# A change to a kernel

A Trainium2 kernel in Tile. Each change is traced through the code before it is run; then its result is given, and at the end why.

## The inputs

The reference program's inputs, by name, type and shape:

~~~text
x: float32 [6250, 256]
src: int32 [206250]
dst: int32 [206250]
L0_gnn_W: float32 [256, 64]
L0_gnn_Wl: float32 [4, 64]
L0_gnn_Wr: float32 [4, 64]
L0_gnn_b: float32 [64]
L0_mix_t: float32 [4]
L0_mix_w_qkv: float32 [256, 384]
L0_mix_mem_kv: float32 [2, 4, 32, 4]
L0_mix_w_out: float32 [128, 256]
L0_mix_b_out: float32 [256]
L0_mix_g_out: float32 [256]
L0_mix_g_pre: float32 [256]
L0_ffn_router_w: float32 [8, 256]
L0_ffn_w1: float32 [8, 256, 256]
L0_ffn_b1: float32 [8, 256]
L0_ffn_w2: float32 [8, 256, 256]
L0_ffn_b2: float32 [8, 256]
~~~

## The kernel

This version passes the check below. Parts that the changes do not touch are left out, as marked.

~~~python
from contextlib import ExitStack
import concourse.bass as bass
import concourse.tile as tile
from concourse import mybir
from concourse._compat import with_exitstack
from concourse.masks import make_identity
F32 = mybir.dt.float32
F16 = mybir.dt.float16
BF16 = mybir.dt.bfloat16
I32 = mybir.dt.int32
AF = mybir.ActivationFunctionType
OP = mybir.AluOpType
AX = mybir.AxisListType
PSUM = bass.MemoryType.PSUM
P = 128
GT = 4
U = 2
CB = 16
BW = 2 * CB
OWN = 4097
PB = 16
CPT = 35
CW = 36
S = 4
SN = P // S
GC = 12
CELLS = ((1, 11), (0, 11), (0, 12), (0, 12))
# ... lines 28 to 50 left out
):
    nc = tc.nc
    N, D = x.shape
    (NE,) = src.shape
    FO = gnn_W.shape[1]
    H = gnn_Wl.shape[0]
    HF = H * FO
    _, MH, DH, NM = mem_kv.shape
    HID = MH * DH
    NX, _, FF = w1.shape
    DC = D // P
    FC = FF // P
    assert D == HF == 2 * P and HID == P
    NT = -(-N // P)
    NPAD = NT * P
    last = N - (NT - 1) * P
    EC = -(-NE // P)
    e_full, e_rest = divmod(NE, P)
    NBT = -(-EC // CB)
    NST = -(-EC // BW)
    NQ = -(-NT // U)
    NB = NQ + NQ % 2
    BB = min(CB, 512 // NB)
    assert BW % BB == 0 and U == 2
    mean = NE * last / N
    CPL = min(CPT, -(-int(mean + 4 * mean ** 0.5) // P))
    TW = H + FO + 1
    VW = HF + H
    CS = CPT // S
    assert CS * S <= CPT and CS * (S - 1) - 1 + GC == CPT
    KW = 2 * HID + 1
    O_TAB = 3 * HID
    O_EL = O_TAB + H + FO
    PW = O_EL + H
    assert NPAD > N and PW <= 512 and last > 0
    groups = [(t0, min(GT, NT - t0)) for t0 in range(0, NT, GT)]
    sizes, rest = [], NT
# ... lines 88 to 90 left out
            rest -= n
    sizes = [GT] * (rest // GT) + ([rest % GT] if rest % GT else []) + sizes
    blocks = [(sum(sizes[:i]), n) for i, n in enumerate(sizes)]
    cp = ctx.enter_context(tc.tile_pool(name="const", bufs=1))
    ident = cp.tile([P, P], F32, name="ident")
    make_identity(nc, ident)
    identb = cp.tile([P, P], BF16, name="identb")
    nc.vector.tensor_copy(identb, ident)
    iota_i = cp.tile([P, P], I32, name="iota_i")
    nc.gpsimd.iota(iota_i, pattern=[[1, P]], base=0, channel_multiplier=0)
    iota_f = cp.tile([P, P], F32, name="iota_f")
    nc.vector.tensor_copy(iota_f, iota_i)
    iota_b = cp.tile([P, P], BF16, name="iota_b")
    nc.vector.tensor_copy(iota_b, iota_i)
    iota_h = cp.tile([P, P], F16, name="iota_h")
    nc.vector.tensor_copy(iota_h, iota_i)
    piota_i = cp.tile([P, 1], I32, name="piota_i")
    nc.gpsimd.iota(piota_i, pattern=[[0, 1]], base=0, channel_multiplier=1)
    piota = cp.tile([P, 1], F32, name="piota")
    nc.vector.tensor_copy(piota, piota_i)
    ones = cp.tile([P, P], F32, name="ones")
    nc.vector.memset(ones, 1.0)
    eps_t = cp.tile([P, 1], F32, name="eps_t")
    nc.vector.memset(eps_t, 1e-5)
    stats = cp.tile([P, NT, 2], F32, name="stats")
    rstd = cp.tile([P, NT], F32, name="rstd")
    el = cp.tile([P, NT, H], F32, name="el")
    elw = cp.tile([P, NT, S, 3, H], BF16, name="elw")
    nc.gpsimd.memset(elw, 0.0)
    grid = cp.tile([P, NQ, NBT, 2, 2], F16, name="grid")
    ntot = cp.tile([NQ, NBT], F32, name="ntot")
    count = cp.tile([P, NQ, U, S], F32, name="count")
    quarter = cp.tile([P, U, S, NBT], F16, name="quarter")
    for u in range(U):
        for i in range(S):
            nc.gpsimd.memset(quarter[:, u, i], float((u + 1) * S + i))
    lack = cp.tile([P, GC, S, 2], F32, name="lack")
    for i in range(S):
        nc.gpsimd.memset(lack[:, :, i], float(P + SN * i))
    lo = cp.tile([P, U, 1 + CW], I32, name="lo")
    nc.gpsimd.memset(lo, 0)
    ones16 = cp.tile([P, P], F16, name="ones16")
    nc.vector.memset(ones16, 1.0)
    upto = cp.tile([P, P], F16, name="upto")
    nc.vector.tensor_scalar(upto, iota_f, piota, -1.0, op0=OP.is_le, op1=OP.mult)
    upto_own = cp.tile([P, P], F16, name="upto_own")
    nc.vector.tensor_scalar(upto_own, iota_f, piota, float(OWN), op0=OP.is_equal, op1=OP.mult)
    nc.vector.tensor_tensor(upto_own, upto_own, upto, op=OP.add)
    less_own = cp.tile([P, 1], F32, name="less_own")
    nc.vector.memset(less_own, -float(OWN))
    flag = cp.tile([1, 1], I32, name="flag")
    table = tc.dram_tile([NPAD, TW], F32, name="table")
    eltab = tc.dram_tile([NPAD, H], F32, name="eltab")
    base_y = tc.dram_tile([NPAD, D], F32, name="base_y")
    def load_rows(dst_tile, source, t0, n, rows):
        full = n if (t0 + n) * P <= rows else n - 1
        if full < n:
            nc.vector.memset(dst_tile[:, full, :], 0.0)
        if full:
            nc.sync.dma_start(
                out=dst_tile[:, :full, :],
                in_=source[t0 * P:(t0 + full) * P, :].rearrange("(t p) d -> p t d", p=P),
            )
        if full < n:
            r = rows - (t0 + full) * P
            nc.sync.dma_start(out=dst_tile[:r, full, :], in_=source[(t0 + full) * P:rows, :])
    def row_of(pool, source, n, name):
        t = pool.tile([P, n], F32, name=name)
        nc.scalar.dma_start(
            out=t, in_=bass.AP(tensor=source.tensor, offset=source.offset, ap=[[0, P], [1, n]])
        )
        return t
    def load_ids(pool, name, s_ap, pad):
        t_i = pool.tile([P, EC], I32, name=name)
        if e_rest:
            nc.vector.memset(t_i[:, EC - 1:EC], pad)
            nc.sync.dma_start(
                out=t_i[:e_rest, EC - 1:EC],
                in_=s_ap[e_full * P:NE].rearrange("(p o) -> p o", o=1),
            )
        nc.sync.dma_start(
            out=t_i[:, :e_full], in_=s_ap[:e_full * P].rearrange("(p c) -> p c", p=P)
        )
        return t_i
    def load_edges(pool):
        return load_ids(pool, "src_i", src, NB * U * P), load_ids(pool, "dst_i", dst, N)
    def pairs(ap):
        names = "abcd"[:len(ap.shape) - 2]
        spaced = " ".join(names)
        return ap.rearrange(f"p {spaced} (n two) -> p {spaced} n two", two=2)
    qx = ExitStack()
    qp = qx.enter_context(tc.tile_pool(name="mixq", bufs=1, side="right"))
    qw = qx.enter_context(tc.tile_pool(name="mixw", bufs=2, side="right"))
    kx = ExitStack()
    kp = kx.enter_context(tc.tile_pool(name="mixk", bufs=1, side="right"))
    mps_ctx = ExitStack()
    mps = mps_ctx.enter_context(tc.tile_pool(name="mixp", bufs=1, space=PSUM))
    sx = ExitStack()
    sp = sx.enter_context(tc.tile_pool(name="sort", bufs=1))
    sps = sx.enter_context(tc.tile_pool(name="sortp", bufs=1, space=PSUM))
    delta = sp.tile([NB, NB], F16, name="delta")
    nc.vector.tensor_scalar(delta, iota_f[:NB, :NB], piota[:NB], None, op0=OP.is_equal)
    starts = sp.tile([NB, BW // CB, CB, 2], F32, name="starts")
    nc.vector.memset(starts, 1.0)
    nc.vector.memset(starts[:, :, 0:1, 0:1], 0.0)
    one_none = sp.tile([P, 2], F16, name="one_none")
    nc.vector.memset(one_none, 0.0)
    nc.vector.memset(one_none[:, 0:1], 1.0)
    bid = sp.tile([P, EC, 2], F16, name="bid")
    va = sp.tile([P, EC, 2], F16, name="va")
    vb = sp.tile([P, EC, 2], F16, name="vb")
    with tc.tile_pool(name="ids", bufs=1) as lp:
        src_i, dst_i = load_edges(lp)
        t_i = lp.tile([P, EC], I32, name="t_i")
        t_i2 = lp.tile([P, EC], I32, name="t_i2")
        def twice(a):
            return a[:, :, None].to_broadcast([P, EC, 2])
        nc.vector.tensor_single_scalar(t_i, src_i, 8, op=OP.logical_shift_right)
        nc.vector.tensor_copy(bid, twice(t_i))
        nc.vector.tensor_single_scalar(t_i2, dst_i, 2, op=OP.logical_shift_right)
        nc.gpsimd.tensor_copy(va, twice(t_i2))
        nc.vector.tensor_scalar(
            dst_i, dst_i, 3, 9, op0=OP.bitwise_and, op1=OP.logical_shift_left
        )
        nc.vector.tensor_single_scalar(src_i, src_i, U * P - 1, op=OP.bitwise_and)
        nc.vector.scalar_tensor_tensor(
            t_i, src_i, float(P), dst_i, op0=OP.add, op1=OP.add
        )
        nc.gpsimd.tensor_copy(vb, twice(t_i))
    wcat = kp.tile([P, DC, PW], F32, name="wcat")
    nc.scalar.dma_start(out=wcat[:, :, :3 * HID], in_=w_qkv.rearrange("(c p) f -> p c f", p=P))
    nc.scalar.dma_start(
        out=wcat[:, :, O_TAB + H:O_EL], in_=gnn_W.rearrange("(c p) f -> p c f", p=P)
    )
    wlr = kp.tile([2 * H, FO], F32, name="wlr")
    nc.scalar.dma_start(out=wlr[:H, :], in_=gnn_Wr)
    nc.scalar.dma_start(out=wlr[H:, :], in_=gnn_Wl)
    gpre = kp.tile([P, DC], F32, name="gpre")
    nc.scalar.dma_start(
        out=gpre, in_=g_pre.rearrange("(c p) -> p c", p=P), allow_slow_non_contiguous=True
    )
    brow = row_of(qp, b_out, D, "brow")
    grow = row_of(qp, g_out, D, "grow")
    wo = kp.tile([P, D], F32, name="wo")
    nc.scalar.dma_start(out=wo, in_=w_out)
    mk = kp.tile([P, NM], F32, name="mk")
    nc.scalar.dma_start(out=mk, in_=mem_kv[0].rearrange("h d m -> (h d) m"))
    mv = kp.tile([P, NM], F32, name="mv")
    nc.scalar.dma_start(out=mv, in_=mem_kv[1].rearrange("h d m -> (h d) m"))
    lr_ps = mps.tile([FO, 2 * H], F32, name="tp")
    nc.tensor.transpose(lr_ps, wlr, ident[:2 * H, :2 * H])
    lrT = kp.tile([FO, 2 * H], F32, name="lrT")
    nc.scalar.copy(lrT, lr_ps)
    for c in range(DC):
        wt_ps = mps.tile([FO, P], F32, name="tp")
        nc.tensor.transpose(wt_ps, wcat[:, c, O_TAB + H:O_EL], ident)
        wT = qw.tile([FO, P], F32, name="wT")
        nc.scalar.copy(wT, wt_ps)
        wlr_ps = mps.tile([P, 2 * H], F32, name="pr")
        nc.tensor.matmul(wlr_ps, lhsT=wT, rhs=lrT, start=True, stop=True)
        nc.scalar.copy(wcat[:, c, O_TAB:O_TAB + H], wlr_ps[:, :H])
        nc.scalar.copy(wcat[:, c, O_EL:PW], wlr_ps[:, H:])
        nc.vector.tensor_scalar(
            wcat[:, c, :3 * HID], wcat[:, c, :3 * HID], gpre[:, c:c + 1], None, op0=OP.mult
        )
    q_all = qp.tile([P, NT, HID], F32, name="q_all")
    kv = kp.tile([P, NT, KW], F32, name="kv")
    nc.gpsimd.memset(kv[:, :, KW - 1:KW], 1.0)
    kmax = kp.tile([P, HID], F32, name="kmax")
    def xn_of():
        return qw.tile([P, D], F32, name="xn")
    def project(t0, n):
        xt = qw.tile([P, GT, D], F32, name="xt")
        load_rows(xt, x, t0, n, N)
        root = float(D) ** -0.5
        for j in range(n):
            nc.scalar.activation(
                xn_of(), xt[:, j, :], AF.Copy, scale=1.0 / D, accum_out=stats[:, t0 + j, 0:1]
            )
        mroot = qw.tile([P, GT], F32, name="mroot")
        nc.scalar.activation(mroot[:, :n], stats[:, t0:t0 + n, 0], AF.Copy, scale=-root)
        for j in range(n):
            nc.scalar.activation(
                xn_of(), xt[:, j, :], AF.Square, scale=root, bias=mroot[:, j:j + 1],
                accum_out=stats[:, t0 + j, 1:2],
            )
        var = stats[:, t0:t0 + n, 1]
        rs = rstd[:, t0:t0 + n]
        nc.scalar.activation(rs, var, AF.Sqrt, bias=eps_t)
        nc.vector.reciprocal(rs, rs)
        rn = qw.tile([P, GT], F32, name="rn")
        nc.scalar.activation(rn[:, :n], var, AF.Sqrt, scale=float(D))
        nc.vector.tensor_mul(rn[:, :n], rn[:, :n], rs)
        nc.vector.tensor_scalar_max(rn[:, :n], rn[:, :n], 1e-12)
        nc.vector.reciprocal(rn[:, :n], rn[:, :n])
        nc.vector.tensor_scalar_mul(rn[:, :n], rn[:, :n], float(D) ** 0.5)
        shift = qw.tile([P, GT], F32, name="shift")
        nc.vector.scalar_tensor_tensor(
            shift[:, :n], stats[:, t0:t0 + n, 0], -1.0, rs, op0=OP.mult, op1=OP.mult
        )
        tab = qw.tile([P, GT, TW - 1 + H], F32, name="tab")
        for j in range(n):
            t = t0 + j
            xn = xn_of()
            nc.scalar.activation(
                xn, xt[:, j, :], AF.Identity, bias=shift[:, j:j + 1], scale=rstd[:, t:t + 1]
            )
            xT_ps = mps.tile([P, DC, P], F32, name="tp")
            for c in range(DC):
                nc.tensor.transpose(xT_ps[:, c, :], xn[:, c * P:(c + 1) * P], ident)
            xT = qw.tile([P, DC, P], F32, name="xT")
            nc.scalar.copy(xT, xT_ps)
            pr = mps.tile([P, PW], F32, name="pr")
            for c in range(DC):
                nc.tensor.matmul(
                    pr, lhsT=xT[:, c, :], rhs=wcat[:, c, :], start=(c == 0), stop=(c == DC - 1)
                )
            nc.scalar.activation(q_all[:, t, :], pr[:, :HID], AF.Copy, scale=rn[:, j:j + 1])
            nc.scalar.activation(
                kv[:, t, :2 * HID], pr[:, HID:3 * HID], AF.Copy, scale=rn[:, j:j + 1]
            )
            nc.scalar.copy(tab[:, j, :], pr[:, O_TAB:PW])
        nc.gpsimd.tensor_copy(el[:, t0:t0 + n, :], tab[:, :n, TW - 1:])
        nc.gpsimd.memset(tab[:, :n, TW - 1:TW], 1.0)
        nc.sync.dma_start(
            out=table[t0 * P:(t0 + n) * P, :].rearrange("(t p) f -> p t f", p=P),
            in_=tab[:, :n, :TW],
        )
    sw_ctx = ExitStack()
    sw = sw_ctx.enter_context(tc.tile_pool(name="sortw", bufs=2))
    def flat(t):
        return t.rearrange("p a b -> p (a b)")
    def sort_batch(t):
        c0 = t * BW
        w = min(BW, EC - c0)
        cs = slice(c0, c0 + w)
        ends = [min(w, a + CB) for a in range(0, w, CB)]
        nb = len(ends)
        bs = slice(t * (BW // CB), t * (BW // CB) + nb)
        def two(a, n):
            return a[:, :, None, :].to_broadcast([a.shape[0], w, n, 2])
        def row(a, n):
            return pairs(a)[:, None].to_broadcast([a.shape[0], w, n, 2])
        ob = sw.tile([P, BW, NB], F16, name="ob")
# ... lines 335 to 338 left out
        n_ps = sps.tile([NB, BW, 2], F32, name="n_ps")
# ... lines 340 to 343 left out
        inc = sw.tile([NB, BW, 2], F16, name="inc")
        nc.vector.tensor_tensor_scan(
            flat(inc[:, :w]), starts.rearrange("q b c two -> q (b c two)")[:, :2 * w],
            flat(n_ps[:, :w]), 0.0, op0=OP.mult, op1=OP.add,
        )
        if w == BW:
# ... lines 350 to 356 left out
        ahead = sw.tile([NB, BW, NB], F16, name="ahead", bufs=1)
# ... lines 358 to 360 left out
        r_ps = sps.tile([P, BW // BB, 512], F32, name="r_ps")
        for i, a in enumerate(range(0, w, BB)):
            z = min(w, a + BB)
            part = r_ps[:, i, :(z - a) * NB]
            nc.tensor.matmul(part, lhsT=upto_own, rhs=flat(ob[:, a:z]), start=True, stop=False)
            nc.tensor.matmul(
                part, lhsT=ones16[:NB, :], rhs=flat(ahead[:, a:z]), start=False, stop=True
            )
        rank = sw.tile([P, BW], F32, name="rank")
# ... lines 370 to 382 left out
        rank2 = sw.tile([P, BW, 2], F16, name="rank2")
# ... lines 384 to 386 left out
        rv = sw.tile([P, BW, 2, NB], F16, name="rv")
# ... lines 388 to 391 left out
        ohp = sw.tile([P, BW, P], F16, name="ohp")
# ... lines 393 to 395 left out
        g_ps = sps.tile([P, BW // CB, 2, NB], F32, name="g_ps")
# ... lines 397 to 409 left out
    def context():
# ... lines 411 to 414 left out
        km_ps = mps.tile([HID, P], F32, name="tp")
        nc.tensor.transpose(km_ps, kmax, ident)
        kcol = kp.tile([P, 2], F32, name="kcol")
        nc.vector.tensor_reduce(kcol[:, 0:1], km_ps, axis=AX.X, op=OP.max)
        nc.vector.tensor_reduce(kcol[:, 1:2], mk, axis=AX.X, op=OP.max)
        kmc = kp.tile([P, 1], F32, name="kmc")
        nc.vector.tensor_max(kmc, kcol[:, 0:1], kcol[:, 1:2])
        kr_ps = mps.tile([P, HID], F32, name="tp")
        nc.tensor.transpose(kr_ps, kmc.to_broadcast([P, P]), ident)
        krow = kp.tile([P, HID], F32, name="krow")
        nc.vector.tensor_copy(krow, kr_ps)
        nkm = kp.tile([P, 1], F32, name="nkm")
        nc.vector.tensor_scalar_mul(nkm, kmc, -1.0)
        emk = kp.tile([P, NM], F32, name="emk")
        nc.scalar.activation(emk, mk, AF.Exp, bias=nkm)
        mm_ps = mps.tile([NM, 2, P], F32, name="tp")
        nc.tensor.transpose(mm_ps[:, 0, :], emk, ident)
        nc.tensor.transpose(mm_ps[:, 1, :], mv, ident)
        memT = kp.tile([NM, 2, P + 1], F32, name="memT")
        nc.vector.memset(memT, 1.0)
        nc.vector.tensor_copy(memT[:, :, :P], mm_ps)
        ctx_ps = mps.tile([P, HID + 1], F32, name="pr")
        nc.tensor.matmul(ctx_ps, lhsT=memT[:, 0, :P], rhs=memT[:, 1, :], start=True, stop=False)
        yield
        for t0, n in groups:
            kk = kv[:, t0:t0 + n, :HID]
            nc.gpsimd.tensor_sub(kk, kk, krow[:, None, :].to_broadcast([P, n, HID]))
            nc.scalar.activation(kk, kk, AF.Exp)
            for t in range(t0, t0 + n):
                rows = P if t < NT - 1 else last
                nc.tensor.matmul(
                    ctx_ps, lhsT=kv[:rows, t, :HID], rhs=kv[:rows, t, HID:KW],
                    start=False, stop=(t == NT - 1),
                )
            yield
        rden = kp.tile([P, 1], F32, name="rden")
        nc.vector.reciprocal(rden, ctx_ps[:, HID:HID + 1])
        nc.vector.tensor_scalar_mul(rden, rden, float(DH) ** -0.5)
        cbd = kp.tile([P, HID], F32, name="cbd")
# ... lines 454 to 457 left out
        cT_ps = mps.tile([P, HID], F32, name="tp")
        nc.tensor.transpose(cT_ps, cbd, ident)
        cT = kp.tile([P, HID], F32, name="cT")
        nc.scalar.copy(cT, cT_ps)
        cw_ps = mps.tile([P, D], F32, name="pr")
# ... lines 463 to 465 left out
    cw = qp.tile([P, D], F32, name="cw")
# ... lines 467 to 472 left out
    elp = kp.tile([P, NT, 3, H], BF16, name="elp")
    rest = kp.tile([P, NT, H], F32, name="rest")
    nc.vector.tensor_copy(elp[:, :, 0, :], el)
    nc.vector.tensor_tensor(rest, el, elp[:, :, 0, :], op=OP.subtract)
    nc.vector.tensor_copy(elp[:, :, 1, :], rest)
    nc.vector.tensor_tensor(rest, rest, elp[:, :, 1, :], op=OP.subtract)
    nc.vector.tensor_copy(elp[:, :, 2, :], rest)
    for i in range(S):
# ... lines 481 to 489 left out
    over = cp.tile([NQ, 1], F32, name="over")
    nc.vector.tensor_reduce(over, ntot, axis=AX.X, op=OP.max)
    nc.vector.tensor_single_scalar(over, over, float(P), op=OP.is_gt)
    f_ps = sps.tile([1, 1], F32, name="n_ps")
    nc.tensor.matmul(f_ps, lhsT=over, rhs=ones[:NQ, 0:1], start=True, stop=True)
    flag_f = cp.tile([1, 2], F32, name="flag_f")
# ... lines 496 to 498 left out
    mps_ctx.close()
    gate = []
    def later(ins):
        tc.add_manual_dep(
            ins.ins, gate[0].ins.name,
            mybir.DependencyInfo(mybir.DependencyClass.NoSync, mybir.DependencyReason.DATA),
        )
    def attention():
        up = qp.tile([P, NT], F32, name="up")
        nc.vector.tensor_scalar_add(up, rstd, 1.0)
        mr = qp.tile([P, NT], F32, name="mr")
        nc.vector.tensor_mul(mr, stats[:, :, 0], rstd)
        for t0, n in groups:
            q_g = q_all[:, t0:t0 + n, :]
            qq = q_g.rearrange("p t (h d) -> p t h d", h=MH)
            qm = qw.tile([P, GT, MH], F32, name="qm")
            later(nc.vector.tensor_reduce(qm[:, :n], qq, axis=AX.X, op=OP.max))
            nc.vector.tensor_sub(qq, qq, qm[:, :n, :, None].to_broadcast([P, n, MH, DH]))
            nc.scalar.activation(q_g, q_g, AF.Exp)
            nc.vector.tensor_reduce(qm[:, :n], qq, axis=AX.X, op=OP.add)
            nc.vector.reciprocal(qm[:, :n], qm[:, :n])
            nc.vector.tensor_mul(qq, qq, qm[:, :n, :, None].to_broadcast([P, n, MH, DH]))
            yield
            o_g = qw.tile([P, GT, D], F32, name="o_g")
            ss = qw.tile([P, GT], F32, name="ss")
            for j in range(n):
                qT_ps = yps.tile([P, P], F32, name="y_ps")
                nc.tensor.transpose(qT_ps, q_all[:, t0 + j, :], ident)
                qT = qw.tile([P, P], F32, name="qT")
                nc.scalar.copy(qT, qT_ps)
                o_ps = yps.tile([P, D], F32, name="y_ps")
                nc.tensor.matmul(o_ps, lhsT=qT, rhs=cw, start=True, stop=True)
                nc.vector.tensor_add(o_g[:, j, :], o_ps, brow)
                sq = qw.tile([P, D], F32, name="sq")
# ... lines 533 to 538 left out
            xt = qw.tile([P, GT, D], F32, name="xt")
            load_rows(xt, x, t0, n, N)
            for j in range(n):
                t = t0 + j
                later(nc.vector.tensor_scalar(
                    xt[:, j, :], xt[:, j, :], up[:, t:t + 1], mr[:, t:t + 1],
                    op0=OP.mult, op1=OP.subtract,
                ))
                nc.vector.scalar_tensor_tensor(
# ... lines 548 to 556 left out
    W = {}
    def open_experts():
        fp = fx.enter_context(tc.tile_pool(name="ffn", bufs=1, side="right"))
        w1s = fp.tile([P, NX, DC, FF], F32, name="w1s")
        w2s = fp.tile([P, NX, FC, D], F32, name="w2s")
        b1r = fp.tile([NX * FC, P], F32, name="b1r")
        nc.sync.dma_start(out=b1r, in_=b1.rearrange("e (c p) -> (e c) p", p=P))
        rws = fp.tile([NX, D], F32, name="rws")
        nc.sync.dma_start(out=rws, in_=router_w)
        b2s = fp.tile([NX, D], F32, name="b2s")
# ... lines 567 to 571 left out
        desc = fp.tile([P, NX], F32, name="desc")
        nc.vector.tensor_scalar(desc, iota_f[:, :NX], -1.0, float(NX), op0=OP.mult, op1=OP.add)
        b1s = fp.tile([P, NX * FC], F32, name="b1s")
        rwT = fp.tile([P, DC, NX], F32, name="rwT")
        b1_ps = yps.tile([P, NX * FC], F32, name="y_ps")
        nc.tensor.transpose(b1_ps, b1r, ident[:NX * FC, :NX * FC])
        nc.vector.tensor_copy(b1s, b1_ps)
        for c in range(DC):
            rw_ps = yps.tile([P, NX], F32, name="y_ps")
# ... lines 581 to 584 left out
        W["fw"] = fx.enter_context(tc.tile_pool(name="ffnw", bufs=1, side="right"))
    results = []
    def finish_steps(hps, yps, x2, t0, n, rows_left, gb, more=None):
# ... lines 588 to 592 left out
        def rows_at(t, k):
            return slice(t * P, (t + k) * P) if isinstance(t, int) else bass.ds(t * P, k * P)
        def front():
            yt = fw.tile([P, GT, D], F32, name="yt")
# ... lines 597 to 603 left out
            em = fw.tile([P, GT, D], F32, name="em")
            nc.vector.tensor_scalar_min(em[:, :n, :], xg, 0.0)
            nc.scalar.activation(em[:, :n, :], em[:, :n, :], AF.Exp)
            nc.vector.scalar_tensor_tensor(
                em[:, :n, :], em[:, :n, :], -1.0, yt[:, :n, :], op0=OP.add, op1=OP.add
            )
            nc.vector.scalar_tensor_tensor(xg, xg, 0.0, em[:, :n, :], op0=OP.max, op1=OP.add)
            mv2 = fw.tile([P, GT, 2], F32, name="mv2")
            for j in range(n):
                bn = fw.tile([P, 6], F32, name="bn2", bufs=4)
                nc.vector.bn_stats(bn, x2[:, j, :])
                nc.vector.bn_aggr(mv2[:, j, :], bn)
            rs2 = fw.tile([P, GT], F32, name="rs2")
            nc.scalar.activation(rs2[:, :n], mv2[:, :n, 1], AF.Sqrt, bias=eps_t)
            nc.vector.reciprocal(rs2[:, :n], rs2[:, :n])
            tokT = fw.tile([P, DC, GT * P], F32, name="tokT")
            lg = fw.tile([P, GT, NX], F32, name="lg")
            for j in range(n):
                tok = fw.tile([P, D], F32, name="tok", bufs=2)
                nc.vector.tensor_scalar(
                    tok, x2[:, j, :], mv2[:, j, 0:1], rs2[:, j:j + 1],
                    op0=OP.subtract, op1=OP.mult,
                )
                tk_ps = yps.tile([P, DC, P], F32, name="y_ps")
# ... lines 628 to 631 left out
                lg_ps = yps.tile([P, NX], F32, name="y_ps")
# ... lines 633 to 639 left out
        def route():
            lg = held["lg"][:, :n, :]
            def small(name, shape):
                return fw.tile([P, GT, *shape], F32, name=name)[:, :n]
            def bc(a):
                return a[:, :, None].to_broadcast([P, n, NX])
# ... lines 646 to 651 left out
            nc.scalar.activation(pr_e, pr_e, AF.Exp)
            nc.vector.tensor_reduce(psum_e, pr_e, axis=AX.X, op=OP.add)
            nc.vector.reciprocal(psum_e, psum_e)
            nc.vector.tensor_mul(pr_e, pr_e, bc(psum_e))
            def pick(oh, mx_v):
                nc.vector.tensor_tensor(oh, lg, bc(mx_v), op=OP.is_equal)
                nc.vector.tensor_mul(oh, oh, desc_b)
                nc.vector.tensor_reduce(pos, oh, axis=AX.X, op=OP.max)
                nc.vector.tensor_tensor(oh, desc_b, bc(pos), op=OP.is_equal)
            pick(oh1, m1)
            nc.vector.scalar_tensor_tensor(lg, oh1, -3.0e38, lg, op0=OP.mult, op1=OP.add)
            nc.vector.tensor_reduce(m2, lg, axis=AX.X, op=OP.max)
            pick(oh2, m2)
            nc.vector.tensor_add(oh1, oh1, oh2)
            nc.vector.tensor_mul(oh1, oh1, pr_e)
            nc.vector.tensor_reduce(psum_e, oh1, axis=AX.X, op=OP.add)
            nc.vector.tensor_scalar_max(psum_e, psum_e, 1e-12)
            nc.vector.reciprocal(psum_e, psum_e)
            comb = small("comb", (NX,))
            nc.vector.tensor_mul(comb, oh1, bc(psum_e))
            for j in range(n):
                cT_p = yps.tile([NX, P], F32, name="y_ps")
                nc.tensor.transpose(cT_p, comb[:, j, :], ident)
                cTs = fw.tile([NX, P], F32, name="cTs", bufs=2)
                nc.scalar.copy(cTs, cT_p)
                yb = yps.tile([P, D], F32, name="y_ps")
# ... lines 678 to 680 left out
        def hidden(e, f):
            if f == 0:
                held[e] = fw.tile([P, FC, GT * P], F32, name="hT", bufs=2)
            if more is not None and f % 2:
                h_ps = more.tile([P, P], F32, name="s_ps")
            else:
                h_ps = hps.tile([P, GT * P], F32, name="h_ps")
# ... lines 688 to 699 left out
        def result(e, js):
            for j in js:
                y_ps = yps.tile([P, D], F32, name="y_ps")
                for f in range(FC):
                    nc.tensor.matmul(
                        y_ps, lhsT=held[e][:, f, j * P:(j + 1) * P], rhs=w2s[:, e, f, :],
                        start=(f == 0), stop=(f == FC - 1),
                    )
                results.append(nc.vector.scalar_tensor_tensor(
                    x2[:, j, :], y_ps, held["comb"][:, j, e:e + 1], x2[:, j, :],
                    op0=OP.mult, op1=OP.add,
                ))
        def store():
            full = n if rows_left is None else n - 1
            if full:
                nc.sync.dma_start(
                    out=out[rows_at(t0, full), :].rearrange("(t p) d -> p t d", p=P),
                    in_=x2[:, :full, :],
                )
            if full < n:
                nc.sync.dma_start(out=out[(NT - 1) * P:N, :], in_=x2[:rows_left, n - 1, :])
# ... lines 721 to 723 left out
        yield
        share = [range(f * n // FC, (f + 1) * n // FC) for f in range(FC)]
        for e in range(NX + 1):
            for f in range(FC):
                if e < NX:
                    hidden(e, f)
                if e:
                    result(e - 1, share[f])
            yield
        store()
    def heads(x2_j, sums, weights):
        ri = held_pool[0].tile([P, H], F32, name="ri")
        nc.vector.tensor_scalar_max(ri, weights, 1e-12)
        nc.vector.reciprocal(ri, ri)
        nc.vector.tensor_tensor(
            x2_j.rearrange("p (h f) -> p h f", h=H), sums,
            ri[:, :, None].to_broadcast([P, H, FO]), op=OP.mult,
        )
    held_pool = []
    gx = ExitStack()
    gw = gx.enter_context(tc.tile_pool(name="edgew", bufs=2))
    held_pool.append(gw)
    pl = gx.enter_context(tc.tile_pool(name="pl", bufs=1, space=PSUM))
    pt = gx.enter_context(tc.tile_pool(name="pt", bufs=1, space=PSUM))
    pe = gx.enter_context(tc.tile_pool(name="pe", bufs=1, space=PSUM))
    pa = gx.enter_context(tc.tile_pool(name="pa", bufs=1, space=PSUM))
    hps = gx.enter_context(tc.tile_pool(name="hp", bufs=1, space=PSUM))
    yps = gx.enter_context(tc.tile_pool(name="yp", bufs=2, space=PSUM))
    none = gw.tile([1, (1 + CPT) * 3 * H], BF16, name="none", bufs=1)
    nc.vector.memset(none, 0.0)
    pv = gx.enter_context(tc.tile_pool(name="pv", bufs=1, space=PSUM))
    bank = pv.tile([P, 512], F32, name="bank")
    ew_s = bank[:, :CPT * H].rearrange("p (c h) -> p c h", h=H)
    gb_s = bank[:, CPT * H:CPT * H + FO]
    words = CPT * H + FO
    iota_p = bank[:, words:words + P // 2]
    iota_q = bank[:, words + P // 2:words + (P + SN) // 2]
    words += (P + SN) // 2
    assert words + 2 * NBT <= 512
    edges = bank[:, words:words + 2 * NBT]
    nc.vector.tensor_copy(iota_p, iota_h.bitcast(F32))
    nc.vector.tensor_copy(iota_q, iota_b[:, :SN].bitcast(F32))
    iota_p, iota_q = iota_p.bitcast(F16), iota_q.bitcast(BF16)
    W["gb_s"] = gb_s
    def twos(ap, n):
        return ap[:, :, None, :].to_broadcast([P, ap.shape[1], n, 2])
    def pack(q):
        ub = gw.tile([P, NBT], I32, name="ub", bufs=1)
        nc.vector.tensor_copy(ub, grid[:, q, :, 1, 0])
        nc.vector.tensor_scalar(
            ub, ub, 511, 5, op0=OP.bitwise_and, op1=OP.logical_shift_right
        )
        uh = gw.tile([P, NBT], F16, name="uh", bufs=1)
        nc.vector.tensor_copy(uh, ub)
        inc = gw.tile([P, U, S, NBT], F32, name="inc", bufs=1)
        for u in range(U):
            ohs = gw.tile([P, S, NBT], F16, name="ohs")
            nc.vector.tensor_tensor(
                ohs, uh[:, None, :].to_broadcast([P, S, NBT]), quarter[:, u], op=OP.is_equal
            )
            here = pl.tile([P, S, NBT], F32, name="s_ps")
            nc.tensor.matmul(flat(here), lhsT=upto, rhs=flat(ohs), start=True, stop=True)
            total = pt.tile([P, S, NBT], F32, name="t_ps")
            nc.tensor.matmul(flat(total), lhsT=ones16, rhs=flat(ohs), start=True, stop=True)
            nc.vector.tensor_tensor_scan(
                flat(inc[:, u]), ones[:, 0:1].to_broadcast([P, S * NBT]), flat(total),
                float(u * CW * P), op0=OP.mult, op1=OP.add,
            )
            nc.vector.tensor_copy(count[:, q, u], inc[:, u, :, NBT - 1])
            nc.vector.tensor_tensor(inc[:, u], inc[:, u], here, op=OP.add)
            nc.vector.tensor_tensor(inc[:, u], inc[:, u], ohs, op=OP.mult)
        half = S // 2
        nc.vector.tensor_tensor(
            inc[:, :, :half], inc[:, :, :half], inc[:, :, half:], op=OP.add
        )
        nc.vector.tensor_tensor(inc[:, 0, :half], inc[:, 0, :half], inc[:, 1, :half], op=OP.add)
        to_i = gw.tile([P, 2, NBT], I32, name="to_i", bufs=1)
        nc.vector.tensor_tensor(to_i[:, 1], inc[:, 0, 0], inc[:, 0, 1], op=OP.add)
        nc.vector.tensor_single_scalar(to_i[:, 0], to_i[:, 1], 7, op=OP.logical_shift_right)
        nc.vector.tensor_single_scalar(to_i[:, 1], to_i[:, 1], P - 1, op=OP.bitwise_and)
        to = gw.tile([P, 2, NBT, 2], F16, name="to")
        for i in range(2):
            nc.scalar.copy(to[:, i], to_i[:, i, :, None].to_broadcast([P, NBT, 2]))
        nc.vector.tensor_copy(
            edges, grid[:, q].rearrange("p t i two -> p (t i two)").bitcast(F32)
        )
        edges_q = edges.bitcast(F16).rearrange("p (t i two) -> p t i two", i=2, two=2)
        iota_2 = pairs(iota_p)[:, None]
        s_ps = pl.tile([P, 2, U * CW], F32, name="s_ps")
        for t0 in range(0, NBT, PB):
            m = min(PB, NBT - t0)
            ohc = gw.tile([P, PB, U * CW], F16, name="ohc")
            nc.vector.tensor_tensor(
                pairs(ohc[:, :m]), twos(to[:, 0, t0:t0 + m], U * CW // 2),
                iota_2[:, :, :U * CW // 2].to_broadcast([P, m, U * CW // 2, 2]),
                op=OP.is_equal,
            )
            rc = gw.tile([P, PB, 2, U * CW], F16, name="rc")
            for i in range(2):
                nc.vector.tensor_tensor(
                    pairs(rc[:, :m, i, :]), pairs(ohc[:, :m]),
                    twos(edges_q[:, t0:t0 + m, i, :], U * CW // 2), op=OP.mult,
                )
            ohp = gw.tile([P, PB, P], F16, name="ohp")
            nc.vector.tensor_tensor(
                pairs(ohp[:, :m]), twos(to[:, 1, t0:t0 + m], P // 2),
                iota_2.to_broadcast([P, m, P // 2, 2]), op=OP.is_equal,
            )
            for t in range(t0, t0 + m):
                nc.tensor.matmul(
                    flat(s_ps), lhsT=ohp[:, t - t0, :], rhs=flat(rc[:, t - t0]),
                    start=(t == 0), stop=(t == NBT - 1),
                )
        s_i = gw.tile([P, 2, U * CW], I32, name="s_i", bufs=1)
        nc.vector.tensor_copy(flat(s_i), flat(s_ps))
        hi = gw.tile([P, U * CW], I32, name="hi", bufs=1)
        nc.vector.tensor_single_scalar(hi, s_i[:, 1], 9, op=OP.logical_shift_right)
        dst_x = gw.tile([P, U * CW], I32, name="dst_x", bufs=3)
        nc.vector.scalar_tensor_tensor(dst_x, s_i[:, 0], 4.0, hi, op0=OP.mult, op1=OP.add)
        gate.append(nc.vector.tensor_scalar_min(dst_x, dst_x, NPAD - 1))
        nc.vector.tensor_single_scalar(
            lo[:, :, 1:], s_i[:, 1].rearrange("p (u c) -> p u c", u=U), 511, op=OP.bitwise_and
        )
        for u in range(min(U, NT - q * U)):
            loc = gw.tile([P, GC, S, 2], BF16, name="loc", bufs=5)
            for i in range(S):
                nc.vector.scalar_tensor_tensor(
                    loc[:, :, i], lo[:, u, i * CS:i * CS + GC, None].to_broadcast([P, GC, 2]),
                    float(-u * P), lack[:, :, i], op0=OP.add, op1=OP.subtract,
                )
            ready[q * U + u] = (gather(dst_x[:, u * CW:], columns(q * U + u)), loc)
    def columns(b):
        return CPT if b < NT - 1 else CPL
    def gather(dst_x, n):
        xe = gw.tile([P, CPT, TW], F32, name="xe", bufs=3)
        for c in range(n):
            nc.gpsimd.indirect_dma_start(
                out=xe[:, c, :],
                out_offset=None,
                in_=table,
                in_offset=bass.IndirectOffsetOnAxis(ap=dst_x[:, c:c + 1], axis=0),
            )
        return xe
    def look(b, k):
        if k == 0:
            oh = gw.tile([P, GC, S, SN], BF16, name="oh", bufs=3)
            nc.vector.tensor_tensor(
                pairs(oh.rearrange("p g s n -> p (g s) n")),
                pairs(iota_q)[:, None].to_broadcast([P, GC * S, SN // 2, 2]),
                twos(ready[b][1].rearrange("p g s two -> p (g s) two"), SN // 2),
                op=OP.is_equal,
            )
            seen[b] = oh, pe.tile([P, 1 + CPT, 3, H], F32, name="e_ps")
        elif k < 3:
            oh, e_ps = seen[b]
            gh = GC // 2
            g0 = (k - 1) * gh
            t_ps = pt.tile([P, gh, P], BF16, name="t_ps")
            for g in range(gh):
                nc.tensor.transpose(
                    t_ps[:, g, :], oh[:, g0 + g].rearrange("p s n -> p (s n)"), identb
                )
            ohT = gw.tile([P, gh, P], BF16, name="ohT")
            nc.scalar.copy(ohT, t_ps)
            if k == 1:
                nc.tensor.matmul(
                    e_ps.rearrange("p c i h -> p (c i h)"), lhsT=identb[0:1, :], rhs=none,
                    start=True, stop=False,
                )
            for g in range(gh):
                nc.tensor.matmul(
                    e_ps[:, g0 + g::CS][:, :S].rearrange("p s i h -> p s (i h)"),
                    lhsT=ohT[:, g, :],
                    rhs=elw[:, b].rearrange("p s i h -> p s (i h)"),
                    start=False, stop=(g0 + g == GC - 1),
                )
    def weights(xe, e_ps, n, behind):
        z = gw.tile([P, CPT, H], F32, name="z")[:, :n]
        nc.vector.tensor_reduce(
            z, e_ps[:, 1:1 + n].rearrange("p c i h -> p c h i"), axis=AX.X, op=OP.add
        )
        ins = nc.vector.tensor_add(z, z, xe[:, :n, :H])
        tc.keep_in_program_order(ins)
        for other in behind:
            tc.add_manual_dep(
                ins.ins, other.ins.name,
                mybir.DependencyInfo(mybir.DependencyClass.NoSync, mybir.DependencyReason.DATA),
            )
        nc.vector.scalar_tensor_tensor(z, z, 0.2, z, op0=OP.mult, op1=OP.max)
        ew = gw.tile([P, CPT, H], F32, name="ew")[:, :n]
        nc.scalar.activation(ew, z, AF.Exp)
        nc.vector.tensor_copy(ew_s[:, :n], ew)
    def sums(i, oh, xe, a_ps, end):
        g0, g1 = CELLS[i]
        g1 = min(g1, end - i * CS + 1)
        n = g1 - g0
        c0 = i * CS - 1 + g0
        ohw = gw.tile([P, GC, H, SN], F32, name="ohw")
        nc.vector.tensor_tensor(
            ohw[:, :n],
            oh[:, g0:g1, i, None, :].to_broadcast([P, n, H, SN]),
            ew_s[:, c0:c0 + n, :, None].to_broadcast([P, n, H, SN]),
            op=OP.mult,
        )
        for c in range(c0, c0 + n):
            nc.tensor.matmul(
                a_ps[:, i].rearrange("f h n -> f (h n)"),
                lhsT=xe[:, c, H:],
                rhs=ohw[:, c - c0].rearrange("p h n -> p (h n)"),
                start=(c == c0), stop=(c == c0 + n - 1),
            )
    todo = [[attention(), 3 * len(groups)]]
    def some_more(calls=None):
        steps = 1 if calls is None else -(-sum(max(1, n) for _, n in todo) // calls)
        while todo and steps:
            try:
                next(todo[0][0])
                todo[0][1] -= 1
                steps -= 1
            except StopIteration:
                todo.pop(0)
                if "fw" not in W:
                    qx.close()
                    open_experts()
    ready = {}
    seen = {}
    pack(0)
    for k in range(S):
        look(0, k)
    pack(1)
    for t0, n in blocks:
        x2 = gw.tile([P, GT, D], F32, name="x2", bufs=3)
        for j in range(n):
            b = t0 + j
            xe, _ = ready.pop(b)
            oh, e_ps = seen.pop(b)
            if n < GT:
                some_more(n - j)
            weights(xe, e_ps, columns(b), results[-GT:] if n == 1 else [])
            a_ps = pa.tile([FO + 1, S, H, SN], F32, name="a_ps")
            for k in range(S):
                sums(k, oh, xe, a_ps, columns(b))
                if b + 1 < NT:
                    look(b + 1, k)
                if k == 1 and b % U == U - 1 and b + U + 1 < NT:
                    pack(b // U + 2)
                if n == GT:
                    some_more()
            a_s = gw.tile([FO + 1, H, S, SN], F32, name="a_s")
            nc.scalar.copy(a_s.rearrange("f h s n -> f s h n"), a_ps)
            hd_ps = yps.tile([P, H, FO + 1], F32, name="y_ps")
            for h in range(H):
                nc.tensor.transpose(
                    hd_ps[:, h, :], a_s[:, h].rearrange("f s n -> f (s n)"),
                    ident[:FO + 1, :FO + 1],
                )
            heads(x2[:, j, :], hd_ps[:, :, :FO], hd_ps[:, :, FO])
        rows_left = None if (t0 + n) * P <= N else last
        more = pl if n == 1 else None
        todo.append([finish_steps(hps, yps, x2, t0, n, rows_left, gb_s, more), NX + 3])
    seen_n = count[0:1].rearrange("p q u s -> p (q u) s")[:, :NT]
    away = cp.tile([1, NT, S], F32, name="away")
    away2 = cp.tile([1, NT, S], F32, name="away2")
# ... lines 987 to 999 left out
    )
    nc.vector.tensor_tensor(away, away, away2, op=OP.add)
    nc.vector.tensor_reduce(
        flag_f[:, 1:2], away.rearrange("p b s -> p (b s)"), axis=AX.X, op=OP.max
    )
    nc.vector.tensor_tensor(flag, flag_f[:, 0:1], flag_f[:, 1:2], op=OP.add)
    while todo:
        some_more()
# ... lines 1008 to 1012 left out
    with tc.If(over_n > 0):
        with ExitStack() as gx:
            ap_ = gx.enter_context(tc.tile_pool(name="accp", bufs=1))
            gw = gx.enter_context(tc.tile_pool(name="allw", bufs=2))
            held_pool[0] = gw
            acc = ap_.tile([P, NT * VW], F32, name="acc")
            nc.vector.memset(acc, 0.0)
            src_i, dst_i = load_edges(ap_)
            src_f = ap_.tile([P, EC], F32, name="src_f")
            nc.vector.tensor_copy(src_f, src_i)
            nc.vector.tensor_scalar_min(src_i, src_i, NPAD - 1)
            with tc.tile_pool(name="allp", bufs=4, space=PSUM) as aps:
                with tc.For_i(0, EC, 1) as c:
                    ix = gw.tile([P, 2], I32, name="ix")
                    nc.vector.tensor_copy(ix[:, 0:1], src_i[:, bass.ds(c, 1)])
                    nc.vector.tensor_copy(ix[:, 1:2], dst_i[:, bass.ds(c, 1)])
                    s_f = gw.tile([P, 1], F32, name="s_f")
                    nc.vector.tensor_copy(s_f, src_f[:, bass.ds(c, 1)])
                    le = gw.tile([P, H], F32, name="le")
                    xe = gw.tile([P, TW], F32, name="xe1")
                    for t_x, tab_x, i in ((le, eltab, 0), (xe, table, 1)):
                        nc.gpsimd.indirect_dma_start(
                            out=t_x,
                            out_offset=None,
# ... lines 1037 to 1039 left out
                    z = gw.tile([P, H], F32, name="z1")
                    nc.vector.tensor_add(z, le, xe[:, :H])
                    nc.vector.scalar_tensor_tensor(z, z, 0.2, z, op0=OP.mult, op1=OP.max)
                    v = gw.tile([P, VW], F32, name="v1")
                    nc.scalar.activation(v[:, HF:VW], z, AF.Exp)
                    nc.vector.tensor_tensor(
                        v[:, :HF].rearrange("p (h f) -> p h f", h=H),
                        xe[:, None, H:H + FO].to_broadcast([P, H, FO]),
                        v[:, HF:VW, None].to_broadcast([P, H, FO]),
                        op=OP.mult,
                    )
                    for t in range(NT):
                        oh = gw.tile([P, P], F32, name="oh1")
                        nc.vector.tensor_scalar(
                            oh, iota_f, float(t * P), s_f, op0=OP.add, op1=OP.is_equal
                        )
                        a1 = aps.tile([P, VW], F32, name="a1")
# ... lines 1057 to 1059 left out
            with tc.tile_pool(name="allf", bufs=2) as fw, tc.tile_pool(
                name="hp2", bufs=2, space=PSUM
            ) as hp2, tc.tile_pool(name="yp2", bufs=2, space=PSUM) as yp2:
                def finish(t0, n, rows_left):
                    x2 = fw.tile([P, GT, D], F32, name="x2")
                    for j in range(n):
# ... lines 1066 to 1070 left out
                        sums = fw.tile([P, VW], F32, name="sums")
# ... lines 1072 to 1085 left out
_INS = [
# ... lines 1087 to 1090 left out
def kernel(**inputs):
# ... lines 1092 to 1095 left out
    from concourse.bass_utils import run_bass_kernel_spmd as _run
    nc = _bacc.Bacc("TRN2", target_bir_lowering=False, num_devices=1)
    arrays, args = {}, []
    for name in _INS:
        a = _np.ascontiguousarray(inputs[name])
        arrays[f"in_{name}_dram"] = a
        args.append(
            nc.dram_tensor(
# ... lines 1104 to 1107 left out
    args.append(
        nc.dram_tensor(
# ... lines 1110 to 1117 left out
~~~

## The check

Each version is built for the chip and then run in the instruction-level simulator with its race detector on. The run must end, and the outputs must be finite and agree with the reference within bounds. A version can fail by a data race, a semaphore race, a deadlock, NaN or inf, wrong values, a read of memory that it has not written, or a refusal by the build. The simulator fills memory that was never written with NaN and refuses most reads of bytes that still belong to an earlier tile. Tile gives a tile its slot at its first write; tiles of one tag take their slots in the order in which the code first writes them, while other ready work may be reordered; a deadlock over slots is found when the kernel is built. The race detector takes semaphore waits and drains, with what follows from them, as order. Queue order serves between TensorE's matmuls and transposes, except in the row-tile case below; on another engine it does not order a compute instruction's write after an earlier compute instruction's read, whatever the distance. It also counts as data races, when nothing orders them, two engines on one PSUM bank and 32-partition quadrant, reads included; two matmuls from different row tiles of one tiling mode into one bank and quadrant; and two Pool instructions in which different Q7 cores both read or both write the same 16 partitions, the cores being counted from each operand's start partition. A wait on an engine's compute instruction covers its earlier compute instructions. Most reads of SBUF or PSUM bytes last written under another tensor's name are refused, padding included.

## Change 1, to the kernel above

~~~diff
--- before.py
+++ after.py
@@ -207,6 +207,7 @@
             return a[:, :, None].to_broadcast([P, EC, 2])
         nc.vector.tensor_single_scalar(t_i, src_i, 8, op=OP.logical_shift_right)
         nc.vector.tensor_copy(bid, twice(t_i))
+        nc.vector.tensor_single_scalar(dst_i, dst_i, 1, op=OP.add)
         nc.vector.tensor_single_scalar(t_i2, dst_i, 2, op=OP.logical_shift_right)
         nc.gpsimd.tensor_copy(va, twice(t_i2))
         nc.vector.tensor_scalar(
@@ -840,7 +841,7 @@
         nc.vector.tensor_single_scalar(hi, s_i[:, 1], 9, op=OP.logical_shift_right)
         dst_x = gw.tile([P, U * CW], I32, name="dst_x", bufs=3)
         nc.vector.scalar_tensor_tensor(dst_x, s_i[:, 0], 4.0, hi, op0=OP.mult, op1=OP.add)
-        gate.append(nc.vector.tensor_scalar_min(dst_x, dst_x, NPAD - 1))
+        gate.append(nc.vector.tensor_single_scalar(dst_x, dst_x, 1, op=OP.subtract))
         nc.vector.tensor_single_scalar(
             lo[:, :, 1:], s_i[:, 1].rearrange("p (u c) -> p u c", u=U), 511, op=OP.bitwise_and
         )
@@ -862,6 +863,8 @@
                 out_offset=None,
                 in_=table,
                 in_offset=bass.IndirectOffsetOnAxis(ap=dst_x[:, c:c + 1], axis=0),
+                bounds_check=NPAD - 1,
+                oob_is_err=False,
             )
         return xe
     def look(b, k):
~~~

### Trace

1. Hunks in order.
 - Hunk 1: one added VectorE add raises `dst_i` by 1 in place in pool `ids`, before the shift into `t_i2` and the mask/shift.
 - Hunk 2: in `pack`, the clamp of `dst_x` (tag bufs=3, [P, 72] int32) becomes a subtraction of 1. The instruction is still the one appended to `gate`.
 - Hunk 3: the indirect loads into `xe` (tag bufs=3, [P, 35, TW]) get `bounds_check=NPAD - 1, oob_is_err=False`.
 No pool, PSUM bank or tile size changes.

2. Does the +1 survive the encoding? Take dst 7: it becomes 8, so `va` is 2 and `dst_i` is (8 & 3) << 9 = 0. Take dst 6: 7 gives `va` 1 and 3 << 9 = 1536. `vb` is (src & 255) + 128 + at most 1536, so at most 1919, below 2048 and exact in F16. `va` grows by at most one. In `pack`, `4.0 * s_i[:,0] + hi` rebuilds dst+1, and the subtraction restores dst. Real edges keep their index.

3. Do other readers of `dst_i` see the raised value? `t_i2` and the mask/shift both follow the add, and Tile orders these dependent instructions. The fallback under `tc.If` calls `load_edges(ap_)` and loads fresh ids, so it is untouched. `ub` and `lo` use only the low nine bits of the second word, which hold src+128. This place holds up.

4. What does an empty slot hold? `s_ps` is a sum of one-hot products over 128 partitions and the `NBT` blocks; a slot that no edge maps to sums to zero in both words. Formerly dst_x was 0 and the gather fetched row 0 of `table`, a real written row. Now 4*0 + 0 - 1 = -1.

5. Are there empty slots inside the gathered columns? `columns(b)` is 35 for ordinary blocks, hence 35*128 = 4480 slots per node tile; `CPL` is the mean plus four standard deviations for the last. The positions come from the scan of totals, offset by `u * CW * P`, so a tile's edges fill a run and leave the rest of the capacity empty. Unless every tile were exactly full, some slots are -1, on the first tile as on a middle or last one.

6. What does the gather do at -1? With limit NPAD-1 and `oob_is_err=False`, the evident purpose is that an index outside 0..NPAD-1 moves nothing. The Trainium skill does not say how a negative index compares. If it is rejected, the row of `xe[:, c, :]` for that partition stays unwritten. If it passes a one-sided signed comparison, the address is one row before `table`, outside the tile.

7. Who else writes those rows of `xe`? `gather` allocates the tile and issues only the column loads; there is no memset. On the first trips the three slots occupy fresh `edgew` memory, either never written or last written under another tile's name. From the fourth tile a slot holds rows of an earlier `xe`, still not this tile's data.

8. Are the skipped rows read? `weights` does `nc.vector.tensor_add(z, z, xe[:, :n, :H])` with n = 35 and all 128 partitions, so it reads them without a mask. This comes first, for b = 0. `sums` then uses `lhsT=xe[:, c, H:]` as well, again over all partitions.

9. Could the zero one-hot protect the result? For an empty slot `lo` is 0, so `loc` is 0 - u*128 - (128 + 32*i), negative, and never equals `iota_q`; the one-hot is 0. That would hide finite leftovers, but a zero times NaN or times exp of a huge leftover is NaN in `ohw`, and `a_ps` would carry it on. The mask comes after the refused read in any case.

10. Are the new operands legal? The subtraction runs on SBUF int32 on VectorE with small values, exact in fp32. `gate[0].ins` remains a VectorE instruction. The gather keeps its index operand and queue; Tile still sees each column as written by its DMA and makes `weights` wait on it. The wait proves completion of the DMA, not that every row was moved.

11. Weighing: encoding, fallback and ordering hold. The fault is the empty slots: index -1 makes the gather skip rows that `weights` reads in full at b = 0. The forecast is a read of memory not written under this tile's name, or an access out of bounds if -1 is not skipped. NaN in the outputs is the next likely form, if the simulator treats the bytes as merely NaN-filled. A pass would need -1 to yield some harmless finite row.

Verdict before the run: it reads memory that it has not written, or goes out of bounds (chance of passing: 7 in 100).

### Result

The version produced NaN or inf.

~~~text
NonfiniteError: xe_6605 has 716 nan elements, 3.995535714285714%
~~~

## Trying a fix

Steps 7 and 8 found it. In `xe_6605`, 716 NaN at 3.9955% means 17920 elements: the 128 x 35 x 4 read `xe[:, :n, :H]`. With `H` = 4 that is 179 skipped slots. `gather` must zero the columns first, on the Pool queue that already waits for the slot.

~~~diff
--- before.py
+++ after.py
@@ -858,4 +858,5 @@
     def gather(dst_x, n):
         xe = gw.tile([P, CPT, TW], F32, name="xe", bufs=3)
+        nc.gpsimd.memset(xe[:, :n, :], 0.0)
         for c in range(n):
             nc.gpsimd.indirect_dma_start(
~~~

Every skipped row now holds finite zeros; its one-hot is zero, so it adds nothing to `a_ps`. Tile orders the memset before the column loads. The memset becomes the first write of `xe` and waits for one of three slots, as the first gather did, on the same engine. VectorE, with its kept program order, gains no instruction. No space is added. A small risk of a scheduling or numeric surprise remains. Chance of passing: 88 in 100.

The patched version passed the check.

The run confirms that zeroed rows let the check pass; it was not run on a chip. The patch cures the fault and keeps the skip; it rests on index -1 being skipped. It adds an order: every column load now waits for the memset of its whole tile. "Must zero" is too strong: `tensor_scalar_max(dst_x, dst_x, 0)` after the subtraction would also give finite rows, at the price of the skip. Which engine runs the memset was not tested alone.

## Why change 1 failed

A load that skips a row writes nothing there, and by the check's rule memory that was never written holds NaN. Before the change an empty slot had index 0, so it fetched the written row 0 of `table`, and each read row of `xe` had been written.

On a chip (not run) the add would take leftover bytes: a large one makes `AF.Exp` inf, and 0 times inf is NaN.

The trace in hindsight. Steps 4, 5, 7 and 8 decided it, and they hold. The real cause was found.

In "The mask comes after the refused read in any case", step 9 had in mind a read of memory not written under this tile's name; the run reported NaN in `xe` instead. Its order holds, since `weights` reads `xe` before `sums` applies the one-hot. Step 11 ranked the refused read above the NaN, which is what came.

Step 6 left open whether -1 is skipped; the NaN rows point to a skip, in the simulator only. Step 5's empty slots were inferred, since parts of `sort_batch` are left out; the NaN rows bear them out. The patched version writes each row that `weights` reads before the loads skip any.

To carry over. When a bounds check lets an indirect load skip rows, work out which indices fall outside the bounds, those of empty slots included, and check that something writes each skipped destination row before it is read.
